# A change to a kernel

A Trainium2 kernel in raw Bass. Each change is traced through the code before it is run; then its result is given, and at the end why.

## The inputs

From the reference program:

~~~python
kernel_name = 'mk_gnn_preln_d4_gnn_r16_9e0f8b'
~~~

The reference program's inputs, by name, type and shape:

~~~text
x: float32 [6250, 96]
src: int32 [100000]
dst: int32 [100000]
L0_gnn_qW: float32 [96, 96]
L0_gnn_kW: float32 [96, 96]
L0_gnn_vW: float32 [96, 96]
L1_gnn_W: float32 [96, 96]
L1_gnn_b: float32 [96]
L3_gnn_W1: float32 [96, 96]
L3_gnn_b1: float32 [96]
L3_gnn_W2: float32 [96, 96]
L3_gnn_b2: float32 [96]
~~~

## The kernel

This version passes the check below. Parts that the changes do not touch are left out, as marked.

~~~python
from contextlib import ExitStack
import concourse.bass as bass
from concourse import mybir
ALU = mybir.AluOpType
ACT = mybir.ActivationFunctionType
AX = mybir.AxisListType
F32, F16, BF16, F8 = mybir.dt.float32, mybir.dt.float16, mybir.dt.bfloat16, mybir.dt.float8e4
I32, U16, U8 = mybir.dt.int32, mybir.dt.uint16, mybir.dt.uint8
P = 128
NODES, EDGES, D, HEADS = 6250, 100000, 96, 4
DH = D // HEADS
TILES = -(-NODES // P)
LAST = NODES - (TILES - 1) * P
GROUP = 2 * P
GROUPS = -(-NODES // GROUP)
WIDE = GROUPS * GROUP
PAIRS = (TILES + 1) // 2
BTILES = 2 * PAIRS
RUN = 36
# ... lines 20 to 25 left out
CHUNK = 5
CHUNKS = GROUPS // CHUNK
CP = 2 * CHUNKS
# ... lines 29 to 32 left out
BANK = 4
UP = -(-GROUPS // BANK)
HOMES = 5
# ... lines 36 to 38 left out
SLOT = RING * BANK * GROUP
# ... lines 40 to 50 left out
class Sig:
    def __init__(self, k, name, start=0):
        self.sem = k.top.enter_context(k.nc.semaphore(name))
        self.base = start
        if start:
            k.pe.sem_inc(self.sem, start)
        k.sigs.append(self)
    def at(self, n):
        return self.base + n
class Beat(Sig):
    def __init__(self, k, name, per, primed=True):
        super().__init__(k, name, per if primed else 0)
        self.per = per
    def at(self, X, e):
        return X * self.per + (e + 1 + self.base)
class Kernel:
    def __init__(self, nc, top):
        self.nc, self.top, self.sigs = nc, top, []
        self.v, self.a, self.pe, self.pool, self.sp = nc.vector, nc.scalar, nc.tensor, nc.gpsimd, nc.sync
    def sig(self, name, start=0):
        return Sig(self, name, start)
    def buf(self, ctx, name, shape, dt):
        return ctx.enter_context(self.nc.sbuf_tensor(name, shape, dt))
    def bank(self, ctx, name, dt=F32):
        return ctx.enter_context(self.nc.psum_tensor(name, [P, 2048 // mybir.dt.size(dt)], dt))
    def settle(self, eng):
        eng.sem_inc(self.spare.sem, 1)
# ... lines 78 to 81 left out
def flat(ap):
    return ap.rearrange("p a d -> p (a d)")
def tiles_of(b):
    return slice(b * RING, (b + 1) * RING)
def signals(k):
    k.spare = k.sig("spare")
    k.const_raw, k.consts, k.ident_b = k.sig("const_raw"), k.sig("consts"), k.sig("ident_b")
    k.x_zero, k.dall_in, k.x_in, k.params_in = (k.sig(x) for x in ("x_zero", "dall_in", "x_in", "params_in"))
    k.below, k.first_ps, k.first, k.edges_in = (k.sig(x) for x in ("below", "first_ps", "first", "edges_in"))
    k.ln_x, k.ln_sum, k.ln_mean, k.ln_cen, k.ln_sq, k.ln_var, k.ln_vare, k.ln_std, k.ln_rstd, k.ln_h = (
        k.sig(x) for x in ("ln_x", "ln_sum", "ln_mean", "ln_cen", "ln_sq", "ln_var", "ln_vare", "ln_std", "ln_rstd",
                           "ln_h"))
    k.lin_tr, k.lin_copied, k.lin_mm, k.lin_out = (k.sig(x) for x in ("lin_tr", "lin_copied", "lin_mm", "lin_out"))
    k.x_plus, k.q_unit, k.q_unit_ps, k.q_root, k.q_scaled, k.q_per, k.q_hi, k.q_lo = (
        k.sig(x) for x in ("x_plus", "q_unit", "q_unit_ps", "q_root", "q_scaled", "q_per", "q_hi", "q_lo"))
    k.bound_in = k.sig("bound_in")
    k.rows_t, k.rows_sb, k.kv_zero = (k.sig(x) for x in ("rows_t", "rows_sb", "kv_zero"))
    k.rows_out = [k.sig(f"rows_out{h}") for h in range(2)]
    k.prepared = k.sig("prepared")
    k.bt, k.val, k.counted, k.before, k.same, k.prod, k.ranked, k.rank, k.hot_r, k.placed, k.slots_out = (
        k.sig(x) for x in ("bt", "val", "counted", "before", "same", "prod", "ranked", "rank", "hot_r", "placed",
                           "slots_out"))
    k.codes, k.decoded, k.planes = k.sig("codes"), k.sig("decoded"), k.sig("planes")
    k.base1, k.full_s, k.full_ps, k.filled_s = (k.sig(x) for x in ("base1", "full_s", "full_ps", "filled_s"))
    attention_signals(k)
    k.most_s, k.most_ps, k.verdict = (k.sig(x) for x in ("most_s", "most_ps", "verdict"))
def constants_and_loads(k, x_in, dst_in, ws):
    v, a, pool, sp = k.v, k.a, k.pool, k.sp
# ... lines 110 to 127 left out
    def sync():
        sp.dma_start(k.dall[:], dst_in.rearrange("(p e) -> p e", p=SCAN)).then_inc(k.dall_in.sem, 16)
# ... lines 130 to 141 left out
def load_edges(k, src_in, dst_in):
    v, a, pe, pool, sp = k.v, k.a, k.pe, k.pool, k.sp
    with ExitStack() as ctx:
# ... lines 145 to 148 left out
        first = k.buf(ctx, "first", [1, GROUPS], I32)
        pc = k.bank(ctx, "pc")
# ... lines 151 to 153 left out
        def gpsimd():
            pool.iota(bound[:], [[GROUP, GROUPS]], base=0, channel_multiplier=0,
                      allow_small_or_imprecise_dtypes=True).then_inc(k.bound_in.sem, 1)
# ... lines 157 to 160 left out
        def vector():
            v.wait_ge(k.dall_in.sem, k.dall_in.at(16))
            v.wait_ge(k.bound_in.sem, k.bound_in.at(1))
# ... lines 164 to 167 left out
            v.wait_ge(k.first_ps.sem, k.first_ps.at(1))
            v.tensor_scalar(first_f[:], pc[0:1, 0:GROUPS], float(STRIDE), float(EDGES - CAP + STRIDE), ALU.mult,
                            ALU.min).then_inc(k.first.sem, 1)
            v.wait_ge(k.first.sem, k.first.at(1))
            v.tensor_scalar(first[:], first_f[:], -float(STRIDE), 0.0, ALU.add, ALU.max).then_inc(k.first.sem, 1)
# ... lines 173 to 180 left out
        def tensor():
            pe.wait_ge(k.consts.sem, k.consts.at(1))
            pe.wait_ge(k.below.sem, k.below.at(2))
            pe.matmul(pc[0:1, 0:GROUPS], k.ones[0:SCAN, 0:1], below[:], start=True, stop=True).then_inc(k.first_ps.sem, 1)
# ... lines 185 to 187 left out
        def scalar():
            a.wait_ge(k.first.sem, k.first.at(2))
# ... lines 190 to 198 left out
        def sync():
            sp.wait_ge(k.first.sem, k.first.at(2))
# ... lines 201 to 207 left out
class Norm:
    def __init__(self, k):
        self.k = k
        self.mean, self.var, self.rstd = k.col
# ... lines 212 to 261 left out
class Linear:
    def __init__(self, k, ctx, name, src, w, cols, bias, finish):
        self.k, self.src, self.w, self.cols, self.finish = k, src, w, cols, finish
        self.rows_in = D + 1 if bias else D
        self.tr = [k.bank(ctx, f"{name}_tr{i}") for i in range(2)]
        self.mm = [k.bank(ctx, f"{name}_mm{i}") for i in range(4)]
# ... lines 268 to 275 left out
    def copies(self, i):
# ... lines 277 to 279 left out
        for h, (j0, j1) in enumerate(((0, 4), (4, RING))):
            a.wait_ge(k.lin_tr.sem, k.lin_tr.at(2 * i + h + 1))
            a.activation(k.aT[i % 2][0:D, j0 * P:j1 * P], self.tr[h][0:D, 0:(j1 - j0) * P],
                         ACT.Copy).then_inc(k.lin_copied.sem, 1)
# ... lines 284 to 327 left out
class Folded:
    PARTS = ((0, 4), (4, RING))
    def __init__(self, k, bank, src, w, ready, eng, finish):
        self.k, self.bank, self.src, self.w, self.ready, self.eng, self.finish = k, bank, src, w, ready, eng, finish
# ... lines 332 to 345 left out
    def copy(self, b, h):
# ... lines 347 to 351 left out
        a.activation(k.aT[h][0:D, 0:(j1 - j0) * P], self.bank[0:D, 0:(j1 - j0) * P], ACT.Copy).then_inc(k.lin_copied.sem, 1)
# ... lines 353 to 360 left out
    def output(self, b, h):
# ... lines 362 to 364 left out
        self.finish(slice(RING * b + j0, RING * b + j1),
                    self.bank[:, 0:(j1 - j0) * D].rearrange("p (t d) -> p t d", d=D)).then_inc(k.lin_out.sem, 1)
# ... lines 367 to 373 left out
class Projection:
    PAIR = 2
    def __init__(self, k, ctx):
        self.k = k
        k.q2 = k.H[:].bitcast(F16)
        self.w2 = k.buf(ctx, "wq_squares", [D, 3 * D], F32)
        self.w = k.buf(ctx, "wq_scaled", [D, 3 * D], F32)
        self.unit = k.buf(ctx, "q_unitb", [P, 3], F32)
        self.per_unit = k.buf(ctx, "q_per_unit", [P, 3], F32)
        self.turned = k.bank(ctx, "q_turned")
        self.out = ctx.enter_context(k.nc.psum_tensor("q_out", [P, self.PAIR, 512], F32))
    def squares(self):
# ... lines 386 to 388 left out
        pe.matmul(self.turned[:, 0:3 * D], k.ones[0:D, :], self.w2[:], start=True, stop=True).then_inc(k.q_unit_ps.sem, 1)
    def roots(self):
        k, v, a, unit = self.k, self.k.v, self.k.a, self.unit
        v.wait_ge(k.q_unit_ps.sem, k.q_unit_ps.at(1))
# ... lines 393 to 397 left out
        a.sqrt(unit[:], unit[:]).then_inc(k.q_root.sem, 1)
    def units(self):
        k, v, a, pe, pool = self.k, self.k.v, self.k.a, self.k.pe, self.k.pool
        unit, per_unit = self.unit, self.per_unit
        v.wait_ge(k.q_root.sem, k.q_root.at(1))
        v.tensor_scalar(unit[:].bitcast(I32), unit[:].bitcast(I32), EXPONENT, None, ALU.bitwise_and).then_inc(k.q_unit.sem, 1)
        v.wait_ge(k.q_unit.sem, k.q_unit.at(4))
        v.tensor_scalar(unit[:], unit[:], 1.0 / TOP, None, ALU.mult).then_inc(k.q_unit.sem, 1)
        v.wait_ge(k.q_unit.sem, k.q_unit.at(5))
        v.reciprocal(per_unit[:], unit[:]).then_inc(k.q_per.sem, 1)
        v.tensor_tensor(k.score_unit[:], unit[:, 0:1], unit[:, 1:2], ALU.mult).then_inc(k.q_per.sem, 1)
        v.tensor_copy(k.v_unit[:], unit[:, 2:3])
        v.wait_ge(k.q_per.sem, k.q_per.at(2))
        v.reciprocal(k.bound[:, 0:1], k.score_unit[:]).then_inc(k.q_per.sem, 1)
        for w in range(3):
            t = v.tensor_scalar(self.w[:, w * D:(w + 1) * D], k.wq[:, w * D:(w + 1) * D], per_unit[0:D, w:w + 1], None,
                                ALU.mult)
        t.then_inc(k.q_scaled.sem, 1)
        v.wait_ge(k.q_per.sem, k.q_per.at(3))
        v.tensor_scalar(k.bound[:, 1:2], k.bound[:, 0:1], -CLIP, None, ALU.mult).then_inc(k.q_per.sem, 1)
        v.wait_ge(k.q_per.sem, k.q_per.at(4))
        v.tensor_scalar(k.bound[:, 0:1], k.bound[:, 0:1], CLIP, None, ALU.mult).then_inc(k.q_per.sem, 1)
        pool.memset(k.kv[:, TILES:BTILES, :, :], 0.0).then_inc(k.kv_zero.sem, 1)
        pe.wait_ge(k.q_scaled.sem, k.q_scaled.at(1))
        a.wait_ge(k.x_plus.sem, k.x_plus.at(BODIES))
# ... lines 423 to 431 left out
    def copy(self, g):
# ... lines 433 to 436 left out
        a.activation(k.aT[g % 2][0:D, 0:n * P], self.turned[0:D, 0:n * P], ACT.Copy).then_inc(k.lin_copied.sem, 1)
# ... lines 438 to 453 left out
        for of, hi, _ in self.places(g):
# ... lines 455 to 470 left out
def bucket_edges(k, projection):
    v, a, pe, pool, sp = k.v, k.a, k.pe, k.pool, k.sp
    with ExitStack() as ctx:
        ti = k.buf(ctx, "ti", [P, GROUPS, RUN], I32)
        base = k.buf(ctx, "base", [P, GROUPS], F32)
# ... lines 476 to 487 left out
        before = [k.buf(ctx, f"before{i}", [P, TILES, 2], BF16) for i in range(2)]
# ... lines 489 to 502 left out
        pt = [projection.turned[:].bitcast(F16)] + [projection.out[:, i, :].bitcast(F16) for i in range(2)]
        pc = k.bank(ctx, "pc2")
# ... lines 505 to 513 left out
        def moved(t, g):
            row = t[:, g, 0:RUN]
            return bass.AP(row.tensor, row.offset, [row.ap[0], [2, TWOS_RUN], [1, RUN]])
        def vector():
# ... lines 518 to 522 left out
            v.wait_ge(k.base1.sem, k.base1.at(2))
# ... lines 524 to 528 left out
            v.tensor_scalar(valid[:], rel[:], float(GROUP - 1), None, ALU.is_le).then_inc(k.prepared.sem, 1)
# ... lines 530 to 575 left out
            v.tensor_reduce(k.filled[:], pc[0:1, 0:2], AX.X, ALU.add).then_inc(k.filled_s.sem, 1)
# ... lines 577 to 611 left out
        def gpsimd():
            pool.iota(base[:], [[GROUP, GROUPS]], base=0, channel_multiplier=0,
                      allow_small_or_imprecise_dtypes=True).then_inc(k.base1.sem, 1)
            pool.memset(tile0[:], 0.0).then_inc(k.base1.sem, 1)
        def tensor():
# ... lines 617 to 626 left out
            for n, (h, i, x) in enumerate((h, i, x) for h, (x0, x1) in enumerate(x_halves) for i in range(2)
# ... lines 628 to 632 left out
                pe.transpose(pt[n // 8 % 3][0:2 * GROUPS, (n % 8) * P:(n % 8 + 1) * P],
                             flat(rows16[:, i, 2 * x:2 * x + 2, :]), identh[:]).then_inc(k.rows_t.sem, 1)
            pe.wait_ge(k.full_s.sem, k.full_s.at(2))
            pe.matmul(pc[0:1, 0:2], k.ones[:, 0:1], k.full[:], start=True, stop=True).then_inc(k.full_ps.sem, 1)
# ... lines 637 to 643 left out
        def tensor_rank(g):
            parts = [same[g % 2][:, j, :].rearrange("p (a t) -> p a t", t=2) for j in range(RUN)]
            parts += [prod[:, :, j, :] for j in range(EVEN, TILES)] + [prod2[:, :, j, :] for j in range(EVEN // 2)]
            to = pr[:, 0:RUN].rearrange("p (a t) -> p a t", t=2)
# ... lines 648 to 664 left out
        def scalar():
            for turn in range(GROUPS + 1):
                g = turn - 1
                if turn:
# ... lines 669 to 671 left out
                    a.activation(rank[:], pr[:, 0:RUN], ACT.Copy).then_inc(k.rank.sem, 1)
                if turn < GROUPS:
# ... lines 674 to 676 left out
                    a.activation(before[turn % 2][:], over(pp[turn % 2][:, 0:TILES], 2), ACT.Copy).then_inc(k.before.sem, 1)
                    projection.copy(turn)
                if turn:
                    a.wait_ge(k.placed.sem, k.placed.at(g + 1))
                    a.activation(placed[:, 0:TILES, g:g + 1], po[:, 0:TILES].unsqueeze(2), ACT.Copy).then_inc(k.slots_out.sem, 1)
                if turn < GROUPS:
                    projection.high(turn)
            for n0 in range(0, 2 * PAIRS, 8):
                n1 = min(n0 + 8, 2 * PAIRS)
                a.wait_ge(k.rows_t.sem, k.rows_t.at(n1))
                a.activation(flat(k.slot_rows[:, n0:n1, :]), pt[n0 // 8 % 3][0:2 * GROUPS, 0:(n1 - n0) * P],
                             ACT.Copy).then_inc(k.rows_sb.sem, 1)
# ... lines 689 to 691 left out
        def spread(eng, h, i):
# ... lines 693 to 695 left out
            to = k.rows_d.rearrange("(x t) i (g e) -> t i g x e", t=2, e=P)
            for odd in range(2):
                eng.dma_start(to[odd, i][:, x0:x1, :], k.slot_rows[odd * GROUPS:(odd + 1) * GROUPS, n0:n0 + x1 - x0, :]
# ... lines 699 to 709 left out
def attention_signals(k):
    k.rows_in = [Beat(k, f"at_rows{i}", 32, primed=False) for i in range(HOMES)]
    k.turned, k.hot, k.hot_d = (Beat(k, f"at_{x}", CP) for x in ("turned", "hot", "hot_d"))
    k.built = Beat(k, "at_built", 2 * GROUPS)
    k.queried, k.scored, k.summed_qk, k.clipped, k.exped = (
        Beat(k, f"at_{x}", CP) for x in ("queried", "scored", "summed_qk", "clipped", "exped"))
    k.taken, k.kv_out = Beat(k, "at_taken", 3 * CP), Beat(k, "at_kv_out", 3 * CP)
    k.slots_s, k.high_d, k.parts_d = (Beat(k, f"at_{x}", n) for x, n in (("slots_s", 2), ("high_d", 2), ("parts_d", 4)))
# ... lines 718 to 725 stand in the diff
    rows = [k.buf(ctx, f"rows{i}", [P, 2, CHUNK * P], F16) for i in range(HOMES)]
    ss = [k.buf(ctx, f"ss{i}", [P, 4, CHUNKS, 2 * TWOS], BF16) for i in range(2)]
    high_d = [k.buf(ctx, f"high_d{i}", [P, CHUNKS * TWOS, HIGH_D, 2], BF16) for i in range(2)]
    low_d = [k.buf(ctx, f"low_d{i}", [P, CHUNKS * TWOS, LOW_D, 2], BF16) for i in range(2)]
    highs, lows = k.buf(ctx, "highs", [P, HIGH_D, 2], BF16), k.buf(ctx, "lows", [P, LOW_D, 2], BF16)
    q2 = [k.buf(ctx, f"q2_{i}", [P, 2, D], F16) for i in range(2)]
# ... lines 732 to 739 left out
    sums = [k.buf(ctx, f"sums{i}", [P, AV], F32) for i in range(2)]
    row = [k.buf(ctx, f"row_{i}", [P, GROUPS, P], U16) for i in range(2)]
    col = [k.buf(ctx, f"col_{i}", [P, GROUPS, P], U16) for i in range(2)]
    rowsum = k.buf(ctx, "rowsum", [P, TILES * UP], F32)
    bits = k.buf(ctx, "bits", [P, TILES * UP], I32)
    most = k.buf(ctx, "most", [P, 2], F32)
# ... lines 746 to 752 stand in the diff
    def lagged(X, c, lag, first, chunks):
        e = c - lag
        if e < 0:
            return () if first else ((X - 1, e + CP),)
        return ((X, e),) if e < chunks else ()
    def units(e):
        g1 = (e % CHUNKS + 1) * CHUNK
        return [(g // BANK + UP * (e // CHUNKS), g - g % BANK, g % BANK + 1)
                for g in range(g1 - CHUNK, g1) if g % BANK == BANK - 1 or g == GROUPS - 1]
    def load_rows(X, e):
        b, i, at = e // CHUNKS, e % HOMES, (e % CHUNKS) * CHUNK * P
        sp.wait_ge(k.turned.sem, k.turned.at(X, e - HOMES))
# ... lines 765 to 785 stand in the diff
            v.wait_ge(k.kv_out.sem, k.kv_out.at(X, 3 * e + n))
        v.wait_ge(k.queried.sem, k.queried.at(X, e))
        v.wait_ge(k.summed_qk.sem, k.summed_qk.at(X, e - 2))
        v.tensor_tensor(qk[i][:].rearrange("p (g d) -> p g d", d=D), pq[:, 0:CHUNK * D].rearrange("p (g d) -> p g d", d=D),
                        kv[i][:, :, 0:D], ALU.mult).then_inc(k.scored.sem, 1)
    def score_sum(X, e):
        i = e % 2
# ... lines 793 to 806 left out
    def factors(X, e):
        b = e // CHUNKS
# ... lines 809 to 814 left out
        high = [P, CHUNKS * TWOS, HIGH_D, 2]
        low = [P, CHUNKS * TWOS, LOW_D, 2]
# ... lines 817 to 822 left out
    def one_hots(X, e):
        b, h, i, c = e // CHUNKS, e % HOMES, e % 2, e % CHUNKS
# ... lines 825 to 827 left out
        v.wait_ge(k.built.sem, k.built.at(X, CHUNK * (e - 1) - 1))
# ... lines 829 to 836 left out
    def vector_step(X, c, first=False, chunks=CP):
        for x, e in lagged(X, c, 2, first, chunks):
            score(x, e)
        for x, e in lagged(X, c, 0, first, chunks):
# ... lines 841 to 868 left out
    def normalize(X, b):
# ... lines 870 to 873 left out
        k.settle(pool)
# ... lines 875 to 878 left out
    def gpsimd_step(X, c, first=False, chunks=CP):
        for x, e in lagged(X, c, 2, first, chunks):
            clip(x, e)
            weigh(x, e)
        for x, e in lagged(X, c, 4, first, chunks):
            if e % CHUNKS == CHUNKS - 1:
                denominate(x, e // CHUNKS)
        for x, e in lagged(X, c, LAG, first, chunks):
            if e % CHUNKS == CHUNKS - 1:
                normalize(x, e // CHUNKS)
    def take(X, e, of):
        i = e % 2
        pe.wait_ge(k.turned.sem, k.turned.at(X, e))
        g0 = (e % CHUNKS) * CHUNK
        for g in of:
# ... lines 894 to 896 left out
            for m in range(2):
                for part in range(2):
                    t = pe.matmul(pk[(3 * e + n) % 2][:, place:place + 2 * D], hT[i][:, 1 + m, g * P:(g + 1) * P],
                                  k.kv[:, 2 * (g0 + g) + m, part, :], start=m == part == 0, stop=m == part == 1)
            if g % 2 == 1 or g == CHUNK - 1:
                t.then_inc(k.taken.sem, 1)
    def query(X, e):
        b, i = e // CHUNKS, e % 2
        pe.wait_ge(k.scored.sem, k.scored.at(X, e - 1))
        if e % CHUNKS == 0:
            pe.wait_ge(k.q_in.sem, k.q_in.at(X, b))
        for g in range(CHUNK):
            for part in range(2):
                t = pe.matmul(pq[:, g * D:(g + 1) * D], hT[i][:, 0, g * P:(g + 1) * P], q2[b][:, part, :],
                              start=part == 0, stop=part == 1)
        t.then_inc(k.queried.sem, 1)
    def total(X, e):
        b, i, g0 = e // CHUNKS, e % 2, (e % CHUNKS) * CHUNK
        pe.wait_ge(k.weighted.sem, k.weighted.at(X, e))
        if g0 == 0:
            pe.wait_ge(k.totalled.sem, k.totalled.at(X, b - 1))
        for g in range(CHUNK):
            t = pe.matmul(pr[:, 0:AV], hs[e % HOMES][:, g, :], wv[i][:, g, :],
                          start=g0 + g == 0, stop=g0 + g == GROUPS - 1)
        t.then_inc(k.summed.sem, 1)
    def build(X, e):
        i, b, g0 = e % 2, e // CHUNKS, (e % CHUNKS) * CHUNK
        pe.wait_ge(k.hot.sem, k.hot.at(X, e))
        pe.wait_ge(k.hot_d.sem, k.hot_d.at(X, e))
        one = hs[e % HOMES][:].rearrange("p g e -> p (g e)").bitcast(BF16).rearrange("p (g e h) -> p g e h", e=P, h=2)
        for g in range(CHUNK):
# ... lines 928 to 937 stand in the diff
            take(x, e, range(4))
            query(x, e)
            take(x, e, range(4, CHUNK))
# ... lines 941 to 961 stand in the diff
        a.wait_ge(k.summed.sem, k.summed.at(X, e - 2))
        a.activation(wv[i][:, :, D:D + HEADS], sc[i][:].rearrange("p (g h) -> p g h", h=HEADS), ACT.Exp,
                     scale=k.score_unit[:]).then_inc(k.exped.sem, 1)
    def copy_q(X, b):
        a.wait_ge(k.queried.sem, k.queried.at(X, CHUNKS * (b + 1) - 1 - CP))
        a.activation(flat(q2[b][:]), k.q2[:, 2 * X + b, :], ACT.Copy).then_inc(k.q_in.sem, 1)
    def copy_kv(X, e):
# ... lines 969 to 971 left out
        for n in range(3):
            count = min(2, CHUNK - 2 * n)
            a.wait_ge(k.taken.sem, k.taken.at(X, 3 * e + n))
            a.activation(flat(kv[i][:, 2 * n:2 * n + count, :]), pk[(3 * e + n) % 2][:, 0:count * 2 * D],
                         ACT.Copy).then_inc(k.kv_out.sem, 1)
    def copy_sums(X, e):
        b = e // CHUNKS
        a.wait_ge(k.summed.sem, k.summed.at(X, e))
        a.wait_ge(k.normed.sem, k.normed.at(X, b - 2))
        a.activation(sums[b][:], pr[:, 0:AV], ACT.Copy).then_inc(k.totalled.sem, 1)
    def scalar_step(X, c, first=False, chunks=CP):
        for x, e in lagged(X, c, 1, first, chunks):
            copy_kv(x, e)
# ... lines 985 to 996 stand in the diff
    def paired(eng, step):
        for c in range(LAG):
            step(0, c, first=True)
        with eng.Fori(0, PAIRS - 1) as X:
            for c in range(LAG, CP):
                step(X, c)
            for c in range(LAG):
                step(X + 1, c)
        for c in range(LAG, last_chunks + LAG + 1):
            step(PAIRS - 1, c, chunks=last_chunks)
    def vector():
# ... lines 1008 to 1016 left out
        v.wait_ge(k.out_c.sem, k.out_c.at(PAIRS - 1, last_tiles * UP - 1))
        v.tensor_copy(bits[:], rowsum[:]).then_inc(k.most_s.sem, 1)
        v.wait_ge(k.normed.sem, k.normed.at(PAIRS - 1, last_tiles - 1))
        v.tensor_reduce(most[:, 1:2], k.odeg[:, 0:TILES], AX.X, ALU.max).then_inc(k.most_s.sem, 1)
        v.wait_ge(k.most_s.sem, k.most_s.at(2))
        v.tensor_scalar(bits[:], bits[:], NIBBLES, None, ALU.bitwise_and)
        v.tensor_scalar(most[:, 1:2], most[:, 1:2], FULLEST, None, ALU.is_gt).then_inc(k.most_s.sem, 1)
        v.wait_ge(k.most_s.sem, k.most_s.at(3))
        v.tensor_reduce(most[:, 0:1], bits[:], AX.X, ALU.max).then_inc(k.most_s.sem, 1)
        v.wait_ge(k.most_s.sem, k.most_s.at(4))
        v.tensor_tensor(k.most[:], most[:, 0:1], most[:, 1:2], ALU.max).then_inc(k.most_s.sem, 1)
# ... lines 1028 to 1036 stand in the diff
    with ExitStack() as ctx:
        pf = k.bank(ctx, "pf")
        high = k.buf(ctx, "highest", [1, 1], F32)
        fits = k.fits
        pe.matmul(pf[0:1, 0:P], k.most[:], k.ident[:], start=True, stop=True).then_inc(k.most_ps.sem, 1)
        v.wait_ge(k.most_ps.sem, k.most_ps.at(1))
        v.tensor_reduce(high[:], pf[0:1, 0:P], AX.X, ALU.max).then_inc(k.verdict.sem, 1)
# ... lines 1044 to 1052 left out
def dense_signals(k):
    k.ring_in = [k.sig(f"ring{r}") for r in range(RING)]
    k.used, k.free, k.done = k.sig("used", RING - 1), k.sig("free", RING), k.sig("done", RING)
    k.u_set, k.exps, k.prods, k.hi, k.res, k.lo, k.hi2, k.res2, k.lo2 = (
        k.sig(x) for x in ("u_set", "exps", "prods", "hi", "res", "lo", "hi2", "res2", "lo2"))
    k.low, k.sums, k.den_ok, k.inv, k.msg = (k.sig(x) for x in ("low", "sums", "den_ok", "inv", "msg"))
    k.agg = k.sig("agg", 1)
    k.deg0, k.deg_sqrt, k.deg_rec, k.deg_end = (k.sig(x) for x in ("deg0", "deg_sqrt", "deg_rec", "deg_end"))
    k.begun, k.part = k.sig("begun"), k.sig("part")
    k.z_sum, k.uf, k.u_hi, k.u_res, k.u_ready = (k.sig(x) for x in ("z_sum", "uf", "u_hi", "u_res", "u_ready"))
    k.ended, k.scaled = k.sig("ended"), k.sig("scaled")
    k.high_s, k.high_t, k.unit, k.unit_ps, k.per_unit = (
        k.sig(x) for x in ("high_s", "high_t", "unit", "unit_ps", "per_unit"))
    k.x_out = k.sig("x_out")
def edge_signals(k):
    k.e_all, k.e_in, k.e_ix, k.e_row = (k.sig(x) for x in ("e_all", "e_in", "e_ix", "e_row"))
    k.e_rel, k.e_hot = k.sig("e_rel", 1), k.sig("e_hot", 1)
    k.e_sum, k.e_acc = k.sig("e_sum", 1), k.sig("e_acc", 1)
    k.e_qk, k.e_score, k.e_clip, k.e_exp, k.e_pub, k.e_rows, k.e_zero = (
        k.sig(x) for x in ("e_qk", "e_score", "e_clip", "e_exp", "e_pub", "e_rows", "e_zero"))
class Blocks:
    def __init__(self, k, ps, U, cols):
        self.k, self.ps, self.U, self.cols = k, ps, U, cols
    def loads(self, p, odd):
        k, sp, i = self.k, self.k.sp, 2 * p + odd
        for r in range(RING):
            if r == RING - 1:
                sp.wait_ge(k.done.sem, k.done.at(RING * i))
            else:
                sp.wait_ge(k.used.sem, k.used.at((RING - 1) * i + r + 1 - (RING - 1)))
            g0 = RING * p + (BANK - 1) * odd
            src = k.c_d[r * RING:(r + 1) * RING, :, g0 * GROUP:(g0 + BANK) * GROUP]
# ... lines 1085 to 1107 left out
        k, sp = self.k, self.k.sp
# ... lines 1109 to 1124 left out
def softmax_dense(k, ps, bank, Y, Ua):
    v, a, pe = k.v, k.a, k.pe
    with ExitStack() as ctx:
# ... lines 1128 to 1202 left out
        def scalar():
            for turn in range(BODIES + 4):
                if turn >= 4:
# ... lines 1206 to 1209 left out
                    a.activation(U[:, t, 3 * D:4 * D], Y[:, t, :], ACT.Copy, scale=LO).then_inc(k.lo2.sem, 1)
                if 3 <= turn < BODIES + 3:
                    b, t = turn - 3, tiles_of(turn - 3)
                    a.wait_ge(k.prods.sem, k.prods.at(b + 1))
                    a.activation(U[:, t, 2 * D:3 * D], Y[:, t, :], ACT.Copy).then_inc(k.hi2.sem, 1)
                if 2 <= turn < BODIES + 2:
# ... lines 1216 to 1219 left out
                    a.activation(U[:, t, 0:D], k.T[:, t, :], ACT.Copy).then_inc(k.hi.sem, 1)
# ... lines 1221 to 1224 left out
        def scalar_sums():
            for i in range(BODIES):
                for j in range(RING):
                    a.wait_ge(k.free.sem, k.free.at(RING * i + j + 1 - RING))
                    a.wait_ge(k.done.sem, k.done.at(RING * i + j + 1))
                    a.activation(lo[:, j, :, :], halves(ps[j])[:, :, 1, :], ACT.Copy, scale=1.0 / LO).then_inc(k.low.sem, 1)
# ... lines 1231 to 1238 left out
                a.activation(Ua[:, tiles, 0:D], k.T[:, tiles, :], ACT.Copy).then_inc(k.hi.sem, 1)
                a.wait_ge(k.res.sem, k.res.at(i + 1))
                a.activation(Ua[:, tiles, D:2 * D], k.T[:, tiles, :], ACT.Copy, scale=LO).then_inc(k.u_ready.sem, RING)
# ... lines 1242 to 1283 left out
def begin(k, b):
# ... lines 1285 to 1288 left out
    v.tensor_scalar(k.H[:, t, :], k.T[:, t, :], ALPHA, None, ALU.mult).then_inc(k.part.sem, 1)
def appnp_dense(k, Ua):
    v, a, pe, sp = k.v, k.a, k.pe, k.sp
    with ExitStack() as ctx:
# ... lines 1293 to 1300 left out
        def loads(n):
            for r in range(RING):
                sp.wait_ge(k.done.sem, k.done.at(RING * n["at"] + r + 1 - RING))
                k.settle(sp)
                sp.dma_start(k.ring[:, r, 0:WIDE], k.t_d[RING * n["body"] + r, :, :]).then_inc(k.ring_in[r].sem, 16)
        def products(n, U):
            for r in range(RING):
                pe.wait_ge(k.free.sem, k.free.at(RING * n["at"] + r + 1 - RING))
                pe.wait_ge(k.ring_in[r].sem, k.ring_in[r].at(16 * n["at"] + 16))
# ... lines 1310 to 1317 left out
        def rows(n):
            for j in range(RING):
# ... lines 1320 to 1329 left out
                v.tensor_tensor(res[j][:], uf[j][:], flat(n["next"][:, tile, 0:D]), ALU.subtract).then_inc(k.u_res.sem, 1)
        def copies(n):
            for j in range(RING):
# ... lines 1333 to 1336 left out
                a.activation(lo[j][:], ps[j][:, D:2 * D], ACT.Copy, scale=1.0 / LO).then_inc(k.low.sem, 1)
                a.wait_ge(k.uf.sem, k.uf.at(of))
                k.settle(a)
                a.activation(flat(n["next"][:, tile, 0:D]), uf[j][:], ACT.Copy).then_inc(k.u_hi.sem, 1)
# ... lines 1341 to 1343 left out
                a.activation(flat(n["next"][:, tile, D:2 * D]), res[j][:], ACT.Copy, scale=LO).then_inc(k.u_ready.sem, 1)
# ... lines 1345 to 1368 left out
def gcn_sums(k, blocks, ps, lo, z, UD, scale, unit, folded, vector_end, scalar_end, ended=None):
# ... lines 1370 to 1385 left out
    def scalar():
        for i in range(BODIES):
            for j in range(RING):
                a.wait_ge(k.free.sem, k.free.at(RING * i + j + 1 - RING))
                a.wait_ge(k.done.sem, k.done.at(RING * i + j + 1))
                a.activation(lo[:, j, :], ps[j][:, D:2 * D], ACT.Copy, scale=1.0 / LO).then_inc(k.low.sem, 1)
# ... lines 1392 to 1409 left out
def gcn_dense(k, ps, bank, U, UD2, high):
    v, a = k.v, k.a
    with ExitStack() as ctx:
# ... lines 1413 to 1433 left out
        def scalar():
            for turn in range(BODIES + 3):
                if turn >= 3:
                    b, t = turn - 3, tiles_of(turn - 3)
                    a.wait_ge(k.res.sem, k.res.at(b + 1))
                    a.activation(U[:, t, D:2 * D], k.T[:, t, :], ACT.Copy, scale=LO).then_inc(k.lo.sem, 1)
                if 2 <= turn < BODIES + 2:
                    b, t = turn - 2, tiles_of(turn - 2)
                    a.wait_ge(k.scaled.sem, k.scaled.at(b + 1))
                    a.activation(U[:, t, 0:D], UD[:, t, :], ACT.Copy).then_inc(k.hi.sem, 1)
# ... lines 1444 to 1465 left out
def gcn_second_dense(k, ps, bank, U, UD, highs, out):
    v, a, pe, sp = k.v, k.a, k.pe, k.sp
    with ExitStack() as ctx:
# ... lines 1469 to 1502 left out
        def scalar():
            for turn in range(BODIES + 1):
                if turn < BODIES:
                    t = tiles_of(turn)
                    a.wait_ge(k.scaled.sem, k.scaled.at(turn + 1))
                    a.activation(U[:, t, 0:D], k.T[:, t, :], ACT.Copy).then_inc(k.hi.sem, 1)
                if turn:
                    b, t = turn - 1, tiles_of(turn - 1)
                    a.wait_ge(k.res.sem, k.res.at(b + 1))
                    a.activation(U[:, t, D:2 * D], k.T[:, t, :], ACT.Copy, scale=LO).then_inc(k.lo.sem, 1)
# ... lines 1513 to 1522 left out
        def store(b):
            n = RING - 1 if b == BODIES - 1 else RING
            sp.wait_ge(k.lin_out.sem, k.lin_out.at(2 * b + 2))
            sp.dma_start(out[RING * b * P:(RING * b + n) * P, :].rearrange("(k p) f -> p k f", p=P),
                         k.X[:, RING * b:RING * b + n, :]).then_inc(k.x_out.sem, 16)
            if n < RING:
                sp.dma_start(out[NODES - LAST:NODES, :], k.X[0:LAST, TILES - 1, :]).then_inc(k.x_out.sem, 16)
# ... lines 1530 to 1532 left out
    sp = k.sp
# ... lines 1534 to 1554 left out
class Edges:
    def __init__(self, k, ctx, src_in, dst_in):
        self.k = k
        self.src = k.buf(ctx, "e_src", [SCAN, COLS], I32)
        self.dst = k.buf(ctx, "e_dst", [SCAN, COLS], I32)
        self.ix = k.buf(ctx, "e_ixb", [SCAN, 2], I32)
        self.rel = k.buf(ctx, "e_relb", [SCAN, 1], F32)
        self.hot = k.buf(ctx, "e_hotb", [SCAN, P], F32)
        self.count0 = k.buf(ctx, "e_count0", [SCAN, P], F32)
        self.row = k.buf(ctx, "e_rowb", [SCAN, 3 * D], F32)
        self.kv = k.buf(ctx, "e_kv", [SCAN, 3 * D], F32)
        self.msg = k.buf(ctx, "e_msg", [SCAN, 2 * D + 1], F32)
        self.sc = k.buf(ctx, "e_sc", [SCAN, HEADS], F32)
        self.acc = k.buf(ctx, "e_accb", [P, TILES, 2 * D + 1], F32)
        self.wide = k.buf(ctx, "e_wide", [P, TILES, 2 * D + 1], F32)
        self.ps = k.bank(ctx, "e_ps")
        self.m_d = k.nc.dram_tensor("e_pairs", [TILES * P, 2 * D + 1], F32).ap()
        self.u_d = k.nc.dram_tensor("e_rows_d", [TILES * P, D], F32).ap()
        k.sp.dma_start(self.src[:], src_in.rearrange("(p e) -> p e", p=SCAN)).then_inc(k.e_in.sem, 16)
        k.sp.dma_start(self.dst[:], dst_in.rearrange("(p e) -> p e", p=SCAN)).then_inc(k.e_in.sem, 16)
        k.v.tensor_scalar(self.count0[:], k.count1[0:SCAN, 0:P], 1.0, None, ALU.subtract).then_inc(k.e_zero.sem, 1)
        for e in (k.v, k.pool):
            e.wait_ge(k.e_in.sem, k.e_in.at(32))
            e.wait_ge(k.e_zero.sem, k.e_zero.at(1))
        k.e_in.base += 32
        k.e_zero.base += 1
    def publish(self, table, rows):
# ... lines 1582 to 1584 left out
        k.sp.wait_ge(k.e_rows.sem, k.e_rows.at(0))
        k.sp.dma_start(table.rearrange("(k p) f -> p k f", p=P), rows).then_inc(k.e_pub.sem, 16)
        for e in (k.v, k.a, k.pool):
            e.wait_ge(k.e_pub.sem, k.e_pub.at(0))
    def sum(self, loads, key, width, attend=False):
# ... lines 1590 to 1592 left out
        def gpsimd():
            pool.wait_ge(k.e_zero.sem, k.e_zero.at(1))
# ... lines 1595 to 1603 left out
        def attention(e):
            q, key_rows, val = self.row[:, 0:D], self.kv[:, D:2 * D], self.kv[:, 2 * D:3 * D]
            v.tensor_tensor(self.msg[:, 0:D], q, key_rows, ALU.mult).then_inc(k.e_qk.sem, 1)
            v.wait_ge(k.e_qk.sem, k.e_qk.at(e + 1))
            v.tensor_reduce(self.sc[:], self.msg[:, 0:D].rearrange("p (h d) -> p h d", d=DH), AX.X,
                            ALU.add).then_inc(k.e_score.sem, 1)
            v.wait_ge(k.e_score.sem, k.e_score.at(e + 1))
            v.tensor_scalar(self.sc[:], self.sc[:], 10.0, -10.0, ALU.min, ALU.max).then_inc(k.e_clip.sem, 1)
            v.memset(self.msg[:, D + HEADS:AV], 1.0)
            v.wait_ge(k.e_exp.sem, k.e_exp.at(e + 1))
            v.tensor_tensor(self.msg[:, 0:D].rearrange("p (h d) -> p h d", d=DH),
                            val.rearrange("p (h d) -> p h d", d=DH), over(self.msg[:, D:D + HEADS], DH), ALU.mult)
        def vector():
            v.memset(self.acc[:, :, 0:width], 0.0).then_inc(k.e_zero.sem, 1)
            v.wait_ge(k.e_zero.sem, k.e_zero.at(1))
            with v.Fori(0, COLS) as e:
# ... lines 1620 to 1627 left out
                with v.Fori(0, TILES) as b:
# ... lines 1629 to 1637 left out
                    part = flat(self.acc[:, bass.ds(b, 1), 0:width])
                    v.tensor_tensor(part, part, self.ps[:, 0:width], ALU.add).then_inc(k.e_acc.sem, 1)
        def scalar():
            with a.Fori(0, COLS) as e:
                a.wait_ge(k.e_clip.sem, k.e_clip.at(e + 1))
                a.activation(self.msg[:, D:D + HEADS], self.sc[:], ACT.Exp).then_inc(k.e_exp.sem, 1)
# ... lines 1644 to 1663 left out
def general_layers(k, x_in, src_in, dst_in, out):
    v, a, sp = k.v, k.a, k.sp
# ... lines 1666 to 1685 left out
    with ExitStack() as ctx:
        E = Edges(k, ctx, src_in, dst_in)
        wide = E.wide
        def step(ins, n=1):
            ins.then_inc(k.e_rows.sem, n)
            k.e_rows.base += n
            v.wait_ge(k.e_rows.sem, k.e_rows.at(0))
# ... lines 1693 to 1707 left out
        v.memset(wide[:, :, 2 * D:2 * D + 1], 1.0).then_inc(k.e_rows.sem, 1)
# ... lines 1709 to 1719 left out
        for x in (k.pe, a):
            x.wait_ge(k.e_rows.sem, k.e_rows.at(0))
# ... lines 1722 to 1728 left out
        v.wait_ge(k.part.sem, k.part.at(0))
        v.sem_inc(k.e_rows.sem, 1)
        for s in range(STEPS):
# ... lines 1732 to 1734 left out
            v.tensor_tensor(k.T, k.T, k.H[:], ALU.add).then_inc(k.e_rows.sem, 1)
        k.e_rows.base += 1
        v.wait_ge(k.e_rows.sem, k.e_rows.at(0))
# ... lines 1738 to 1743 left out
        for name, w, eng, finish in (("e_l3a", k.wl[1], a, relu_to_h), ("e_l3b", k.wl[2], v, relu_add_to_x)):
            v.tensor_tensor(k.T, k.H[:], over(k.dinv[:], D), ALU.mult).then_inc(k.e_rows.sem, 1)
# ... lines 1746 to 1749 left out
            for x in (k.pe, a):
                x.wait_ge(k.e_rows.sem, k.e_rows.at(0))
            linear(k, name, k.T, w, D, True, eng, finish(k))
    store_x(k, out)
def gnn(nc, x_in, src_in, dst_in, qw, kw, vw, w1, b1, w31, b31, w32, b32, out):
    with ExitStack() as top:
# ... lines 1756 to 1759 left out
        v, a, pe, pool, sp = k.v, k.a, k.pe, k.pool, k.sp
        k.rows_d = nc.dram_tensor("slot_rows_d", [BTILES, 2, GROUPS * P], F16).ap()
        k.c_d = nc.dram_tensor("adjacency", [BTILES, P, WIDE], U8).ap()
        k.t_d = nc.dram_tensor("adjacency_t", [BTILES, P, WIDE], U8).ap()
        k.X = k.buf(top, "X", [P, TILES, D], F32)
# ... lines 1765 to 1780 left out
        k.col = [k.buf(top, f"col{i}", [P, TILES], F32) for i in range(3)]
# ... lines 1782 to 1805 left out
        before = [s.base for s in k.sigs]
        with nc.If(dense > 0):
            dense_layers(k, out)
        for s, base in zip(k.sigs, before):
# ... lines 1810 to 1815 left out
def kernel(**inputs):
# ... lines 1817 to 1821 left out
    for name in _INS:
        arr = np.ascontiguousarray(inputs[name])
        arrays[f"in_{name}_dram"] = arr
        args.append(nc.dram_tensor(f"in_{name}_dram", arr.shape, mybir.dt.from_np(arr.dtype), kind="ExternalInput").ap())
    for i, (shape, dtype) in enumerate(_OUTS):
        args.append(nc.dram_tensor(f"out_{i}_dram", shape, mybir.dt.from_np(np.dtype(dtype)), kind="ExternalOutput").ap())
# ... lines 1828 to 1830 left out
~~~

## The check

Each version is built for the chip and then run in the instruction-level simulator with its race detector on. The run must end, and the outputs must be finite and agree with the reference within bounds. A version can fail by a data race, a semaphore race, a deadlock, NaN or inf, wrong values, a read of memory that it has not written, or a refusal by the build. The simulator fills memory that was never written with NaN and refuses most reads of bytes that still belong to an earlier tile. The race detector takes semaphore waits and drains, with what follows from them, as order. Queue order serves between TensorE's matmuls and transposes, except in the row-tile case below; on another engine it does not order a compute instruction's write after an earlier compute instruction's read, whatever the distance. It also counts as data races, when nothing orders them, two engines on one PSUM bank and 32-partition quadrant, reads included; two matmuls from different row tiles of one tiling mode into one bank and quadrant; and two Pool instructions in which different Q7 cores both read or both write the same 16 partitions, the cores being counted from each operand's start partition. A wait on an engine's compute instruction covers its earlier compute instructions. Most reads of SBUF or PSUM bytes last written under another tensor's name are refused, padding included.

## Change 1, to the kernel above

~~~diff
--- before.py
+++ after.py
@@ -718,8 +718,9 @@
     k.weighted, k.summed = Beat(k, "at_weighted", CP), Beat(k, "at_summed", CP)
     k.q_in, k.denom, k.inverse, k.normed = (Beat(k, f"at_{x}", 2) for x in ("q_in", "denom", "inverse", "normed"))
     k.ratio, k.totalled = (Beat(k, f"at_{x}", 2) for x in ("ratio", "totalled"))
-    k.row_out = [Beat(k, f"at_row{b}", 32) for b in range(2)]
-    k.out_c, k.out_t = (Beat(k, f"at_{x}", 2 * UP) for x in ("out_c", "out_t"))
+    k.row_out, k.col_in, k.col_out = ([Beat(k, f"at_{x}{b}", 16 * CHUNKS) for b in range(2)]
+                                      for x in ("row_out", "col_in", "col_out"))
+    k.out_c = Beat(k, "at_out_c", 2 * UP)
     k.av_set = k.sig("av_set")
 def attention_and_adjacency(k, ctx):
     v, a, pe, pool, sp = k.v, k.a, k.pe, k.pool, k.sp
@@ -746,7 +747,6 @@
     pq, pr = k.bank(ctx, "pq"), k.bank(ctx, "pr")
     pk = [k.bank(ctx, f"pk{i}") for i in range(2)]
     pc = [k.bank(ctx, f"pc_{i}") for i in range(2)]
-    pt = [k.bank(ctx, f"pt_{i}") for i in range(2)]
     LAG = 5
     last_tiles = TILES - 2 * (PAIRS - 1)
     last_chunks = last_tiles * CHUNKS
@@ -765,21 +765,33 @@
         k.settle(sp)
         src = k.rows_d[2 * X + b, :, at:at + CHUNK * P]
         sp.dma_start(rows[i][:], src.partition_broadcast(P)).then_inc(k.rows_in[i].sem, 16)
-    def store(X, b):
-        sp.wait_ge(k.out_c.sem, k.out_c.at(X, UP * (b + 1) - 1))
+    def parts(e):
+        u = units(e)
+        return e // CHUNKS, u[0][1], u[-1][1] + u[-1][2], u[-1][0]
+    def send(X, e):
+        b, g0, g1, u = parts(e)
+        c = e % CHUNKS
+        sp.wait_ge(k.out_c.sem, k.out_c.at(X, u))
         k.settle(sp)
-        sp.dma_start(k.c_d[2 * X + b, :, :], flat(row[b][:]).bitcast(U8)).then_inc(k.row_out[b].sem, 16)
-        sp.wait_ge(k.out_t.sem, k.out_t.at(X, UP * (b + 1) - 1))
+        sp.dma_start(k.c_d[2 * X + b, :, g0 * GROUP:g1 * GROUP],
+                     flat(row[b][:, g0:g1, :]).bitcast(U8)).then_inc(k.row_out[b].sem, 16)
+        sp.wait_ge(k.col_out[b].sem, k.col_out[b].at(X, 16 * c + 15 - 16 * CHUNKS))
+        sp.dma_start_transpose(col[b][:, g0:g1, :], flat(row[b][:, g0:g1, :])).then_inc(k.col_in[b].sem, 16)
+    def send_transposed(X, e):
+        b, g0, g1, _ = parts(e)
+        sp.wait_ge(k.col_in[b].sem, k.col_in[b].at(X, 16 * (e % CHUNKS) + 15))
         k.settle(sp)
-        sp.dma_start(k.t_d[2 * X + b, :, :], flat(col[b][:]).bitcast(U8)).then_inc(k.row_out[b].sem, 16)
+        sp.dma_start(k.t_d[2 * X + b, :, g0 * GROUP:g1 * GROUP],
+                     flat(col[b][:, g0:g1, :]).bitcast(U8)).then_inc(k.col_out[b].sem, 16)
     def sync_step(X, c, first=False, chunks=CP):
         if first and c == LAG - 1:
             sp.wait_ge(k.rows_out[1].sem, k.rows_out[1].at(64))
         for x, e in lagged(X, c, 0, first, chunks):
             load_rows(x, e)
         for x, e in lagged(X, c, 3, first, chunks):
-            if e % CHUNKS == CHUNKS - 1:
-                store(x, e // CHUNKS)
+            send(x, e)
+        for x, e in lagged(X, c, 5, first, chunks):
+            send_transposed(x, e)
     def score(X, e):
         i = e % 2
         for n in range(3):
@@ -928,10 +940,8 @@
             u, part = (g0 + g) // BANK + UP * b, (g0 + g) % BANK
             if part == 0:
                 pe.wait_ge(k.out_c.sem, k.out_c.at(X, u - 2))
-                pe.wait_ge(k.out_t.sem, k.out_t.at(X, u - 2))
             to = hd[i][:, g // 2, :, :, g % 2].rearrange("p a b -> p (a b)")
-            pe.matmul(pc[u % 2][:, part * P:(part + 1) * P], one[:, g, :, 1], to, start=True, stop=True)
-            pe.matmul(pt[u % 2][:, part * P:(part + 1) * P], to, one[:, g, :, 1], start=True,
+            pe.matmul(pc[u % 2][:, part * P:(part + 1) * P], one[:, g, :, 1], to, start=True,
                       stop=True).then_inc(k.built.sem, 1)
     def tensor_step(X, c, first=False, chunks=CP):
         for x, e in lagged(X, c, 1, first, chunks):
@@ -941,21 +951,16 @@
             build(x, e)
         for x, e in lagged(X, c, 3, first, chunks):
             total(x, e)
-    def evacuate_c(X, e):
+    def evacuate(X, e):
         b = e // CHUNKS
+        if e % CHUNKS == 0:
+            a.wait_ge(k.row_out[b].sem, k.row_out[b].at(X, -1))
+            a.wait_ge(k.col_in[b].sem, k.col_in[b].at(X, -1))
         for u, g, count in units(e):
+            a.wait_ge(k.built.sem, k.built.at(X, GROUPS * b + g + count - 1))
             k.settle(a)
             a.activation(flat(row[b][:, g:g + count, :]), pc[u % 2][:, 0:count * P], ACT.Copy,
                          accum_out=rowsum[:, bass.ds(X * (2 * UP) + u, 1)]).then_inc(k.out_c.sem, 1)
-    def evacuate_t(X, e):
-        b = e // CHUNKS
-        if e % CHUNKS == 0:
-            a.wait_ge(k.row_out[b].sem, k.row_out[b].at(X, -1))
-        for u, g, count in units(e):
-            a.wait_ge(k.built.sem, k.built.at(X, GROUPS * b + g + count - 1))
-            k.settle(a)
-            a.activation(flat(col[b][:, g:g + count, :]), pt[u % 2][:, 0:count * P],
-                         ACT.Copy).then_inc(k.out_t.sem, 1)
     def exponent(X, e):
         i = e % 2
         a.wait_ge(k.clipped.sem, k.clipped.at(X, e))
@@ -985,12 +990,10 @@
         for x, e in lagged(X, c, 4, first, chunks):
             if e % CHUNKS == CHUNKS - 1:
                 copy_sums(x, e)
-        for x, e in lagged(X, c, 1, first, chunks):
-            evacuate_t(x, e)
         for x, e in lagged(X, c, 2, first, chunks):
             exponent(x, e)
         for x, e in lagged(X, c, 1, first, chunks):
-            evacuate_c(x, e)
+            evacuate(x, e)
         for x, e in lagged(X, c, 0, first, chunks):
             if e % CHUNKS == 0:
                 copy_q(x, e // CHUNKS)
@@ -1028,9 +1031,9 @@
     vector(), paired(pool, gpsimd_step), paired(pe, tensor_step), paired(a, scalar_step), paired(sp, sync_step)
     for e in (v, a, pe, pool, sp):
         for b in range(2):
-            e.wait_ge(k.row_out[b].sem, k.row_out[b].at(PAIRS - 1 if b < last_tiles else PAIRS - 2, 31))
+            for s in (k.row_out[b], k.col_out[b]):
+                e.wait_ge(s.sem, s.at(PAIRS - 1 if b < last_tiles else PAIRS - 2, 16 * CHUNKS - 1))
         e.wait_ge(k.normed.sem, k.normed.at(PAIRS - 1, last_tiles - 1))
-        e.wait_ge(k.out_t.sem, k.out_t.at(PAIRS - 1, last_tiles * UP - 1))
         e.wait_ge(k.most_s.sem, k.most_s.at(5))
 def verdict(k):
     v, pe = k.v, k.pe
~~~

### Trace

1. The diff, in order.
   - Signals: `row_out`, `col_in` and `col_out` become two Beats each with per = `16 * CHUNKS`; `out_t` goes.
   - The two PSUM banks `pt` go.
   - Sync: `store` becomes `send` (store of part of `row` to `c_d`, then a DMA transpose from `row` into `col`) and `send_transposed` (part of `col` to `t_d`), at lags 3 and 5.
   - `build` loses the second matmul and the `out_t` wait; `built` moves to the first matmul.
   - `evacuate_c` and `evacuate_t` merge into `evacuate`, run after `exponent`.
   - The final waits take `row_out` and `col_out`.

2. Constants. GROUPS = 25, CHUNKS = 5, CP = 10, UP = 7, PAIRS = 25, TILES = 49, last_tiles = 1, last_chunks = 5. A primed Beat has base = per, so `at(X, e)` = per·X + e + 1 + per. For the new Beats per = 80.

3. Ranges from `parts`. `units` gives: chunk 0, u0, groups 0-3; chunk 1, u1, 4-7; chunk 2, u2, 8-11; chunk 3, u3 and u4, 12-19; chunk 4, u5 and u6, 20-24. The (g0, g1) pairs are (0,4), (4,8), (8,12), (12,20), (20,25). They cover 25 groups, 25 × 256 = 6400 = WIDE bytes. The last u of each chunk is waited for through `out_c.at(X, u)`. Each DRAM row is fully written.

4. Values. The removed matmul gave sum over slots of `to[k,j] * one[k,e]`, the transpose of the kept product. `row` is U16 with 128 elements per group, so a 128 × 128 blockwise transpose gives `col[j,g,e] = row[e,g,j]`, the same packed counts. The Trainium skill's DMA page asks for 2-byte elements, an SBUF destination, a partition count that is a multiple of 16, and HWDGE. U16, SBUF `col`, 128 partitions and `sp` meet these. The 3-D output form belongs to the builder; no printed line shows it refused. A group offset is 256 bytes, a multiple of 32, given an aligned tensor base. All printed transposes are issued from one queue, so the two-stream corruption does not arise.

5. PSUM. `build` waits `out_c.at(X, u - 2)` before reusing `pc[u % 2]`. `evacuate` waits for `built` at the last group of the unit, and `built` now rides on the matmul it covers. The unit's other matmuls are earlier on TensorE and finish in order. `evacuate_c` had relied on the `built` wait in `evacuate_t`; that wait is now inside the merged loop. No bank conflict appears.

6. Is there a cycle from moving the evacuation behind `exponent`? Scalar step c runs `exponent(c-2)`, which needs `clipped(c-2)` and `summed(c-4)`, then `evacuate(c-1)`. `total(c-4)` is in TensorE step c-1. If build has lag 1 (its loop header is left out), step c-1 builds chunk c-2, which needs units of chunk c-3 at the latest: chunk 3 starting u4 needs u2 of chunk 2; chunk 4 starting u6 needs u4 of chunk 3. Those are evacuated in Scalar step c-2. No cycle on the printed lines.

7. Does `evacuate` overwrite `row` too early? At chunk 0 of a half it waits `row_out[b].at(X, -1)` = 80X + 80 and the same for `col_in[b]`. Five stores and five transposes of 16 per pair reach this only when all earlier ones have ended. These are full counts; both readers of `row` are covered.

8. Does the wait in `send_transposed` name one DMA? It is `col_in[b].at(X, 16 * (e % CHUNKS) + 15)`, 80X + 96 for chunk 0. In sync step c, `send(c-3)` precedes `send_transposed(c-5)`. At step 5 with X = 0 the transposes of chunks 0, 1 and 2 have been issued on `col_in[0]`. The semaphore started at 80, and the wait asks for 96. Any of the three can supply 16, or a mixture of their engine increments can.

9. Could something in between force order? Before transposes 1 and 2, `send` waits for `out_c` of later units and for `col_out`; neither says that transpose 0 has ended. At X = 0 the `col_out` values 16, 32 and 48 are below the priming of 80. `settle` increments `spare` and waits for nothing visible. `evacuate` waits on `col_in` only at the start of a half, chunk 0, for the previous pair. So transposes 0, 1 and 2 are open together at a wait of one count.

10. Does one queue make the completions ordered? The Trainium skill's DMA page states that completion is not FIFO per issuing engine, and that two DMAs in flight sharing a semaphore let an intermediate threshold pass on the later one's increments; it asks for one semaphore per in-flight slot. The printed `rows_in` keeps one per home. The suspicion stands: `t_d` may be stored from a `col` part still being written.

11. The other partial wait: `col_out[b].at(X, 16 * c + 15 - 16 * CHUNKS)` = 80X + 16c + 16. At X = 1, c = 0 this is 96 with 160 as the full value. All five `t_d` stores of the previous pair's half were issued earlier (steps 5 to 9 for b = 0; `send(1, 0)` comes at step 3 of X = 1). By count alone any one of them would meet 96, though the store of chunk 0 is the one meant. No full wait on `col_out` lies between; the wait guards the overwrite of `col`.

12. Tail. With last_chunks = 5 the loop runs c = 5 to 10; lag 5 gives e = 0 to 4, so all are stored. Final waits are `at(24, 79)` for b = 0 and `at(23, 79)` for b = 1, full counts. No deadlock there.

13. Weighing. Arithmetic, coverage, PSUM and the tail hold. The fault met first is the wait on `col_in` at a partial count while later transposes feed the same semaphore; it is present from the first pair. A detector that checks which increments can meet a wait should report a semaphore race, with the data race on `col` as its consequence. The remaining doubt is whether the simulator treats DMAs of one queue as ending in order, in which case the version would pass.

Verdict before the run: it fails with a semaphore race (chance of passing: 24 in 100).

### Result

The version failed with a semaphore race.

~~~text
SemaphoreRace: SP (I-7926) waits for semaphore $188 at_col_in0 >= 96, which can be met by SP (I-7876) (incremented it to 96) and also by SP (I-7922) (incremented it to 128): on hardware the wait may pass after either.
~~~

## Trying a fix

Steps 8 and 9 found it: `at_col_in0 >= 96` is chunk 0's wait, I-7876 its transpose, and I-7922, reaching 128, chunk 2's. Each transpose must await its predecessor; the same rule is applied to step 11's `col_out`, without extra semaphores.

~~~diff
--- before.py
+++ after.py
@@ -773,4 +773,5 @@
         c = e % CHUNKS
         sp.wait_ge(k.out_c.sem, k.out_c.at(X, u))
+        sp.wait_ge(k.col_in[b].sem, k.col_in[b].at(X, 16 * c - 1))
         k.settle(sp)
         sp.dma_start(k.c_d[2 * X + b, :, g0 * GROUP:g1 * GROUP],
@@ -781,4 +782,5 @@
         b, g0, g1, _ = parts(e)
         sp.wait_ge(k.col_in[b].sem, k.col_in[b].at(X, 16 * (e % CHUNKS) + 15))
+        sp.wait_ge(k.col_out[b].sem, k.col_out[b].at(X, 16 * (e % CHUNKS) - 1))
         k.settle(sp)
         sp.dma_start(k.t_d[2 * X + b, :, g0 * GROUP:g1 * GROUP],
~~~

Each transpose or `t_d` store is now issued after the full count of its predecessor on that semaphore, so a later increment follows those counted by either partial wait. Chunk 0 waits for 80X + 80, supplied by priming or the previous pair. Every awaited DMA was issued earlier, so no cycle arises. The values written by the three-dimensional transpose remain the main doubt; no semaphore is added, and a pass is likely. Chance of passing: 80 in 100.

The patched version passed the check.

The run confirms that the order suffices in the check; the patched version was not run on a chip. The patch cures the partial wait on `col_in` but over-orders: overlap of transposes within one half goes, as does overlap of its `t_d` stores, and the `c_d` store needlessly waits too. No run tested the `col_out` line alone. "Each transpose must await its predecessor" is too strong: a semaphore for each transpose in flight would also serve.

## Why change 1 failed

The rule is on the Trainium skill's DMA page: completion is not FIFO per issuing engine, so while transfers on one semaphore overlap, a partial count names none of them. Before the change, ScalarE filled `col` and `out_t` counted it; each `row_out` wait asked for everything issued. A chip is at risk too: mixed engine counts can pass the wait while `col` is partly unwritten, and `t_d` would take stale bytes (not run).

The trace in hindsight. Step 8 decided it and step 10 supplied the rule. One remark is false: step 6 says that the loop header of `build` is left out. The header `for x, e in lagged(X, c, 1, first, chunks):` ends the diff's hunk at old line 937, lines 938 to 940 are printed, and `build(x, e)` is line 941 in the same loop, so lag 1 is certain and the conclusion of step 6 stands without its condition. The recounts hold: 80 + 16 = 96 in steps 8 and 11, 160 for a full first pair, final values 2080 and 2000 behind step 12. The result settles the doubt of step 13 for this case: for a wait at a partial count of their shared semaphore, the check does not treat these transposes of one queue as ending in order. The pass settles step 4: the three-dimensional transpose is built, and the outputs agree. The `col_out` wait of step 11 was never reported by a run; in the patched version each store on it is issued after the full count of the one before.

To carry over. When a DMA stage is cut into pieces that share one semaphore, count how many pieces can be issued before each wait is passed; a threshold below that total names no particular DMA, even on one queue, unless every piece that it leaves out is issued only after the pieces that it counts have landed, or what follows from the waiting engine's earlier waits already shows that the counted pieces have landed.
